# A change to a kernel

A Trainium2 kernel in raw Bass. Each change is traced through the code before it is run; then its result is given, and at the end why.

## The inputs

From the reference program:

~~~python
kernel_name = 'mk_xattn_seq_d4_seqx_r8_cc8a64'
~~~

The reference program's inputs, by name, type and shape:

~~~text
x: float32 [2, 512, 128]
ctx_1024: float32 [2, 77, 128]
L0_xattn_ln1_g: float32 [128]
L0_xattn_ln1_b: float32 [128]
L0_xattn_ln2_g: float32 [128]
L0_xattn_ln2_b: float32 [128]
L0_xattn_ln3_g: float32 [128]
L0_xattn_ln3_b: float32 [128]
L0_xattn_a1_wq: float32 [128, 128]
L0_xattn_a1_wk: float32 [128, 128]
L0_xattn_a1_wv: float32 [128, 128]
L0_xattn_a1_wo: float32 [128, 128]
L0_xattn_a1_bo: float32 [128]
L0_xattn_a2_wq: float32 [128, 128]
L0_xattn_a2_wk: float32 [128, 128]
L0_xattn_a2_wv: float32 [128, 128]
L0_xattn_a2_wo: float32 [128, 128]
L0_xattn_a2_bo: float32 [128]
L0_xattn_ff_w1: float32 [128, 1024]
L0_xattn_ff_b1: float32 [1024]
L0_xattn_ff_w2: float32 [512, 128]
L0_xattn_ff_b2: float32 [128]
L0_xattn_d_q1: float32 [1]
L0_xattn_d_k1: float32 [1]
L0_xattn_d_v1: float32 [1]
L0_xattn_d_w1: float32 [1]
L0_xattn_d_q2: float32 [1]
L0_xattn_d_k2: float32 [1]
L0_xattn_d_v2: float32 [1]
L0_xattn_d_w2: float32 [1]
L1_xattn_Wq: float32 [128, 128]
L1_xattn_bq: float32 [128]
L1_xattn_Wk: float32 [128, 128]
L1_xattn_bk: float32 [128]
L1_xattn_Wv: float32 [128, 128]
L1_xattn_bv: float32 [128]
L1_xattn_Wo: float32 [128, 128]
L1_xattn_ln_gamma: float32 [128]
L1_xattn_ln_beta: float32 [128]
L2_xattn_sa_wq: float32 [128, 128]
L2_xattn_sa_wk: float32 [128, 128]
L2_xattn_sa_wv: float32 [128, 128]
L2_xattn_sa_wo: float32 [128, 128]
L2_xattn_ca_wq: float32 [128, 128]
L2_xattn_ca_wk: float32 [128, 128]
L2_xattn_ca_wv: float32 [128, 128]
L2_xattn_ca_wo: float32 [128, 128]
L2_xattn_ff_w1: float32 [512, 128]
L2_xattn_ff_b1: float32 [512]
L2_xattn_ff_w2: float32 [128, 512]
L2_xattn_ff_b2: float32 [128]
L2_xattn_ln1_g: float32 [128]
L2_xattn_ln1_b: float32 [128]
L2_xattn_ln2_g: float32 [128]
L2_xattn_ln2_b: float32 [128]
L2_xattn_ln3_g: float32 [128]
L2_xattn_ln3_b: float32 [128]
L3_xattn_Wq: float32 [128, 128]
L3_xattn_bq: float32 [128]
L3_xattn_Wk: float32 [128, 128]
L3_xattn_bk: float32 [128]
L3_xattn_Wv: float32 [128, 128]
L3_xattn_bv: float32 [128]
L3_xattn_gamma: float32 [128]
L3_xattn_beta: float32 [128]
~~~

## The kernel

This version passes the check below. Parts that the changes do not touch are left out, as marked.

~~~python
from contextlib import ExitStack
import concourse.bass as bass
from concourse import mybir
F32 = mybir.dt.float32
BF16 = mybir.dt.bfloat16
F16 = mybir.dt.float16
ALU = mybir.AluOpType
ACT = mybir.ActivationFunctionType
AX_X = mybir.AxisListType.X
P = 128
B = 2
SEQ = 512
CTX = 77
D = 128
QT = SEQ // P
NT = B * QT
H0, DH0 = 16, 8
FF0 = 512
FF2 = 512
PAD = 32
# ... lines 21 to 28 left out
COLS = ["L0_ln1_g", "L0_ln1_b", "L0_ln2_g", "L0_ln2_b", "L0_ln3_g", "L0_ln3_b",
        "L1_bq", "L1_bk", "L3_bq", "L3_bk"]
ROWS = ["L0_a1_bo", "L0_a2_bo", "L0_ff_b2", "L1_bv", "L1_ln_gamma", "L1_ln_beta",
        "L2_ln1_g", "L2_ln1_b", "L2_ln2_g", "L2_ln2_b", "L2_ln3_g", "L2_ln3_b", "L2_ff_b2",
        "L3_bv", "L3_gamma", "L3_beta"]
DELTAS = ["d_q1", "d_k1", "d_v1", "d_w1", "d_q2", "d_k2", "d_v2", "d_w2"]
class Signal:
    def __init__(self, sem, book, name):
        self.sem, self.book, self.name, self.count = sem, book, name, 0
    def tick(self, event, by=1):
        self.count += by
        self.book[(self.name, event)] = self.count
        return self.sem, by
    def at(self, event):
        return self.sem, self.book[self.name, event] if self.book.get("full") else 1
    def last(self):
        return self.sem, self.count
class Layer:
    def __init__(self, name, w, heads, self_attention, causal, scale, q_bias=None, k_bias=None, v_bias=None,
                 out=True):
        self.name, self.w, self.H, self.dh = name, w, heads, D // heads
        self.self_attention, self.causal, self.scale = self_attention, causal, scale
        self.q_bias, self.k_bias, self.v_bias, self.out = q_bias, k_bias, v_bias, out
        self.groups = heads // 4
        self.keys = SEQ if self_attention else CTX
        self.key_tiles = QT if self_attention else 1
        self.key_rows = min(self.keys, P)
        per = 2 if self_attention else 8
        self.units = [(t, list(range(h, h + per))) for h in range(0, heads, per) for t in range(QT)]
        self.tiles = [(g, k, j) for g in range(self.groups) for k in range(self.key_tiles) for j in range(4)]
A1 = Layer("a1", ("L0_a1_wq", "L0_a1_wk", "L0_a1_wv", "L0_a1_wo"), 16, True, False, 8 ** -0.5)
A2 = Layer("a2", ("L0_a2_wq", "L0_a2_wk", "L0_a2_wv", "L0_a2_wo"), 16, False, False, 8 ** -0.5)
# ... lines 61 to 66 left out
QUANT_LAYERS = [A1, A2]
DEBUG = False
def first_of(layers, L, b, steps):
    n = 0
    for M in layers:
        if M is L:
            return n + b * len(steps(M))
        n += B * len(steps(M))
# ... lines 75 to 79 left out
def weave(threads):
# ... lines 81 to 83 left out
    while live:
        i = min((t for t in live if t not in waiting), key=lambda t: (clock[t], t))
        step = next(threads[i], None)
        if step is None:
            live.discard(i)
        elif isinstance(step, tuple):
# ... lines 90 to 96 left out
            elif lock in holder:
# ... lines 98 to 102 left out
def build(nc, book, x, ctx_t, weights, ff1, ff2, ff2b, cols, bias_cols, rows, deltas, ident_c, selector_c,
          masks_c, head_mask_c, out):
    with ExitStack() as ctx:
# ... lines 106 to 109 left out
        def signal(name):
            return Signal(ctx.enter_context(nc.semaphore(name)), book, name)
        W = sb("W", [P, len(WEIGHTS), D])
        W1 = sb("W1", [P, 2 * FF0])
        W2 = sb("W2", [P, FF0 // P, D])
        W3 = sb("W3", [P, FF2])
        W4 = sb("W4", [P, FF2 // P, D])
        C = sb("C", [P, len(COLS)])
        BC = sb("BC", [P, 2 * FF0 // P + FF2 // P])
        R_ = sb("Rrows", [P, len(ROWS), D])
        DL = sb("DL", [P, len(DELTAS)])
        IDF = sb("IDF", [P, P])
        IDB = sb("IDB", [P, P], BF16)
        IDH = sb("IDH", [P, P], F16)
# ... lines 124 to 126 left out
        QS_ = sb("QSc", [P, 2, 8])
        HALF = sb("HALF", [P, 8])
        X = sb("X", [P, NT, D])
        N = sb("N", [P, NT, D])
        HT = sb("HT", [P, B, SEQ])
        CT = sb("CT", [P, B * CTX])
# ... lines 133 to 136 left out
        QI = sb("QI", [P, B, SEQ], BF16)
        KI = sb("KI", [P, B, SEQ], BF16)
        BIG = sb("BIG", [P, B, H0, SEQ], BF16)
        BIG2 = sb("BIG2", [P, B, H0, SEQ], BF16)
        KBD = BIG
        KBC = sb("KBC", [P, B, H0, CTX], BF16)
        VI = sb("VI", [P, B, QT, D], BF16)
        VC = sb("VC", [P, B, D], BF16)
        NR = 3
        MX = sb("MX", [P, NR, 8])
        NM0 = sb("NM0", [P, NR, 8])
        Z = sb("Z", [P, NR, 8])
        RZ = sb("RZ", [P, NR, 8])
        RW = sb("RW", [P, NR, 8])
        EB = sb("EB", [P, 8, SEQ])
        E = EB[:, 0:2 * NR, :].rearrange("p (r i) c -> p r i c", i=2)
        PQ = sb("PQ", [P, NR, 2, SEQ], F16)
        PT = sb("PT", [P, 2, 2 * SEQ], BF16)
        OT = sb("OT", [P, B, SEQ])
# ... lines 156 to 159 left out
        KS = BIG2
        QS = BIG
        V1 = sb("V1", [P, B, QT, H0, PAD])
# ... lines 163 to 165 left out
        MT = sb("MT", [P, B, SEQ], BF16)
        OP = sb("OP", [P, B, 4, SEQ])
        RD = sb("RD", [P, NT, H0])
        GE = EB[:, 6:8, :]
        AG = OP
        RB = [psum(f"RB{i}", [P, 2, SEQ]) for i in range(2)]
        TB = [psum(f"TB{i}", [P, SEQ]) for i in range(2)]
        PV = psum("PVb", [P, SEQ])
# ... lines 174 to 181 stand in the diff
        stored = signal("stored")
        rows_transposed = signal("rows_transposed")
        projected = signal("projected")
        scores_ready = signal("scores_ready")
        probs_transposed = signal("probs_transposed")
        values_summed = signal("values_summed")
        output_projected = signal("output_projected")
# ... lines 189 to 202 left out
        maxima_ready = signal("maxima_ready")
        reciprocal_ready = signal("reciprocal_ready")
        probs_taken = signal("probs_taken")
        attention_rows = signal("attention_rows")
        split_begun = signal("split_begun")
        parts_ready = signal("parts_ready")
        values_ready = signal("values_ready")
        row_maxima_ready = signal("row_maxima_ready")
        shift_parts_ready = signal("shift_parts_ready")
        hidden_taken = signal("hidden_taken")
# ... lines 213 to 225 stand in the diff
        padding_set = signal("padding_set")
        padding_zeroed = signal("padding_zeroed")
        def col(name):
            i = COLS.index(name)
            return C[:, i:i + 1]
        def row(name, tiles):
            i = ROWS.index(name)
            return R_[:, i:i + 1, :].to_broadcast([P, tiles, D])
        def weight(name):
            return W[:, WEIGHTS.index(name), :]
        def tiles_of(b):
# ... lines 237 to 242 stand in the diff
        def whole_thread(b, f):
            yield from f.start(b)
            yield from f.pre_norm("ln1", b)
            yield from f.quantised_attention(A1, 0, b)
            yield from f.output(A1, b, "L0_a1_bo")
            yield from f.pre_norm("ln2", b)
            yield from f.quantised_attention(A2, 1, b)
            yield from f.output(A2, b, "L0_a2_bo")
# ... lines 251 to 265 left out
            yield from f.output(CA, b, None)
            yield from f.post_norm(CA.name, b, "L2_ln2_g", "L2_ln2_b", "std")
            yield from f.mlp("ff2", b, False)
            yield from f.post_norm("ff2n", b, "L2_ln3_g", "L2_ln3_b", "std")
            yield from f.queries(L3, b, "ff2n")
            yield from f.float_attention(L3, b)
            yield from f.post_norm(L3.name, b, "L3_gamma", "L3_beta", 1e-6)
# ... lines 273 to 300 stand in the diff
                dram, dst = parts_dram[w, L.name, b], QS if w == "q" else KS
                n = SEQ if w == "q" else L.keys
                sp.wait_ge(*parts_ready.at((w, L.name, b)))
                sp.dma_start(dram[:, :, 0:n].rearrange("t p c -> p t c"), PARTS[:, i, :, 0:n]).then_inc(
                    *parts_in_dram[w, b].tick(L.name, 16))
                if w == "q" and L is L1:
                    sp.wait_ge(*stack_cleared.at(b))
                if w == "k" and L is L1:
                    sp.wait_ge(*constants_set.at("all"))
                sp.wait_ge(*parts_in_dram[w, b].at(L.name))
                for block_no, part in enumerate(Q_PARTS if w == "q" else K_PARTS):
                    src = dram[part, :, 0:n].rearrange("(h d) c -> d h c", d=L.dh)
                    sp.dma_start(dst[block_no * L.dh:(block_no + 1) * L.dh, b, 0:L.H, 0:n], src).then_inc(
# ... lines 314 to 330 left out
            def output(L, b, bias):
# ... lines 332 to 350 left out
            def float_attention(L, b):
# ... lines 352 to 361 left out
                for pair in range(QT // 2):
                    yield T_RETURN
            def post_norm(name, b, gamma, beta, kind):
                yield T_STATS
                yield T_ROOT
                if name == L3.name:
                    out_v = out.rearrange("(t p) d -> p t d", p=P)
                    nc.sync.wait_ge(*residual_ready.at((name, b)))
                    nc.sync.dma_start(out_v[:, tiles_of(b), :], X[:, tiles_of(b), :]).then_inc(
                        *stored.tick("all", 16))
                yield T_SCALE
        @block.sync
        def _(sp):
            weave([whole_thread(b, Sync) for b in range(B)])
            sp.wait_ge(*stored.at("all"))
        class Tensor:
            mb_read = None
            rb_read = [None, None]
            rb_turn = 0
            tb_read = [None, None]
# ... lines 382 to 389 stand in the diff
                    pe.wait_ge(*Tensor.mb_read)
                for t in range(QT):
                    last = pe.transpose(MB[:, t * P:(t + 1) * P], src[:, b * QT + t, :], IDF[:, :])
                last.then_inc(*rows_transposed.tick((name, b)))
                Tensor.mb_read = rows_taken.at((name, b))
            def pre_norm(name, b):
                yield T_STATS
# ... lines 397 to 401 left out
            def project(what, L, b, src, width, reader):
                pe = nc.tensor
                pe.wait_ge(*Tensor.mb_read)
                pe.matmul(MB[:, 0:width], weight(L.w["qk".index(what)]), src, start=True, stop=True).then_inc(
                    *projected.tick((what, L.name, b)))
                Tensor.mb_read = reader
            def project_values(L, b, reader):
                pe = nc.tensor
                pe.wait_ge(*Tensor.mb_read)
                if L.self_attention:
                    for t in range(QT):
                        last = pe.matmul(MB[:, t * P:(t + 1) * P], HT[:, b, t * P:(t + 1) * P], weight(L.w[2]),
                                         start=True, stop=True)
                else:
                    last = pe.matmul(MB[0:CTX, 0:D], CT[:, b * CTX:(b + 1) * CTX], weight(L.w[2]), start=True,
                                     stop=True)
                last.then_inc(*projected.tick(("v", L.name, b)))
# ... lines 419 to 426 stand in the diff
                Tensor.project("k", L, b, src, L.keys, quantised.at(("k", L.name, b)))
                yield T_PROJECT
                yield T_SPREAD
                Tensor.project("q", L, b, HT[:, b, :], SEQ, quantised.at(("q", L.name, b)))
                yield T_PROJECT
                Tensor.project_values(L, b, quantised.at(("v", L.name, b)))
                yield T_PROJECT
                yield TAKE, "passes"
                yield TAKE, "row passes"
                base, count = unit_base(L, b), len(L.units)
                pe.wait_ge(*keys_spread.at((L.name, b)))
                pe.wait_ge(*quantised.at(("v", L.name, b)))
                for u in range(count + 4):
# ... lines 440 to 456 stand in the diff
                        if Tensor.tb_read[g % 2]:
                            pe.wait_ge(*Tensor.tb_read[g % 2])
                        th = TB[g % 2][:, :].bitcast(F16)
                        width = P if L.self_attention else CTX
                        for i in range(2):
                            for j in range(4):
                                m = 4 * i + j
                                last = pe.transpose(th[0:L.key_rows, m * P:(m + 1) * P],
                                                    PQ[:, g % NR, i, j * width:(j + 1) * width], IDH[:, :])
                        last.then_inc(*probs_transposed.tick(g))
                        Tensor.tb_read[g % 2] = probs_taken.at(g)
                    if u >= 4:
                        g = base + u - 4
                        t, heads = L.units[u - 4]
# ... lines 471 to 474 left out
                        for m, h in enumerate(heads):
                            o = PV[:, t * P + h * DH0:t * P + (h + 1) * DH0]
                            if L.self_attention:
                                for j in range(QT):
                                    c = (QT * m + j) * P
                                    last = pe.matmul(o, ptv[:, c:c + P], VI[:, b, j, h * DH0:(h + 1) * DH0],
                                                     start=(j == 0), stop=(j == QT - 1))
                            else:
                                last = pe.matmul(o, ptv[0:CTX, m * P:(m + 1) * P],
                                                 VC[0:CTX, b, h * DH0:(h + 1) * DH0], start=True, stop=True)
# ... lines 485 to 489 left out
            def output(L, b, bias):
# ... lines 491 to 496 left out
                for t in range(QT):
# ... lines 498 to 502 left out
            def mlp(name, b, gated):
                pe = nc.tensor
                w1, w2 = (W1, W2) if gated else (W3, W4)
                if not gated:
                    pe.wait_ge(*residual_ready.at((CA.name, b)))
                    Tensor.transpose_rows("ff2_x", b, X)
                yield TAKE, "passes"
                pe.wait_ge(*rows_taken.at(("ln3" if gated else "ff2_x", b)))
                for c in range(4):
                    slot = c % 2
                    if Tensor.tb_read[slot]:
                        pe.wait_ge(*Tensor.tb_read[slot])
# ... lines 515 to 518 left out
                    pe.matmul(TB[slot][:, :], w1[:, c * P:(c + 1) * P], HT[:, b, :], start=True,
                              stop=True).then_inc(*hidden_ready.tick((name, b, c)))
                    Tensor.tb_read[slot] = hidden_taken.at((name, b, c))
# ... lines 522 to 525 left out
                for t in range(QT):
# ... lines 527 to 532 left out
            def keys_values(L, b):
                src = HT[:, b, :] if L.self_attention else CT[:, b * CTX:(b + 1) * CTX]
                Tensor.project("k", L, b, src, L.keys, split_begun.at(("k", L.name, b)))
# ... lines 536 to 538 left out
            def queries(L, b, source):
                nc.tensor.wait_ge(*residual_ready.at((source, b)))
                Tensor.transpose_rows(L.name + "_x", b, X)
# ... lines 542 to 548 left out
            def score_tile(L, b, n):
# ... lines 550 to 554 left out
                slot = gn % 2
                pe.wait_ge(*Tensor.tb_read[slot])
                o = TB[slot][0:kn, lo:SEQ]
                pe.matmul(o, KS[:, b, h, k * P:k * P + kn], QS[:, b, h, lo:SEQ], start=True, stop=False)
                last = pe.matmul(o, SEL[:, h, 0:kn], MT[:, b, lo:SEQ], start=False, stop=not L.causal)
                if L.causal:
                    last = pe.matmul(TB[slot][0:kn, lo:lo + P], IDB[:, 0:kn], MASK[:, 1, :], start=False, stop=True)
                last.then_inc(*shifted_scores_ready.tick(gn))
                Tensor.tb_read[slot] = tile_exp_ready.at(gn)
            def value_tile(L, b, n):
# ... lines 565 to 572 left out
                pe.matmul(PV[PAD * j:PAD * (j + 1), lo:SEQ], V1[:, b, k, 4 * g + j, :], EB[:, gn % 8, lo:SEQ],
                          start=(k == 0), stop=(k == L.key_tiles - 1), skip_group_check=True).then_inc(
                    *values_added.tick(gn))
            def float_attention(L, b):
# ... lines 577 to 580 left out
                for u, (t, heads) in enumerate(L.units):
                    slot = Tensor.rb_turn = 1 - Tensor.rb_turn
                    pe.wait_ge(*Tensor.rb_read[slot])
                    for m, h in enumerate(heads):
                        q = QS[:, b, h, t * P:(t + 1) * P]
                        if L.self_attention:
                            w = (t + 1) * P
                            pe.matmul(RB[slot][:, m, 0:w], q, KS[:, b, h, 0:w], start=True, stop=False)
                            last = pe.matmul(RB[slot][:, m, t * P:w], IDB[:, :], MASK[:, 0, :], start=False,
                                             stop=True)
                        else:
                            o = RB[slot][:, m // 4, (m % 4) * CTX:(m % 4 + 1) * CTX]
                            masked = L.causal and t == 0
                            last = pe.matmul(o, q, KS[:, b, h, 0:CTX], start=True, stop=not masked)
                            if masked:
                                last = pe.matmul(o, IDB[:, :], MASK[:, 0, 0:CTX], start=False, stop=True)
                    last.then_inc(*row_scores_ready.tick((L.name, b, u)))
                    Tensor.rb_read[slot] = row_maxima_ready.at((L.name, b, u))
# ... lines 599 to 604 left out
                for t in range(QT):
                    last = pe.transpose(mb[:, t * P:(t + 1) * P], SP[:, b * QT + t, :], IDB[:, :])
# ... lines 607 to 621 left out
                for pair in range(QT // 2):
                    slot = Tensor.rb_turn = 1 - Tensor.rb_turn
                    pe.wait_ge(*Tensor.rb_read[slot])
                    for i in range(2):
                        t = 2 * pair + i
                        for g in range(L.groups):
                            last = pe.transpose(RB[slot][:, i, g * P:(g + 1) * P], OP[:, b, g, t * P:(t + 1) * P],
                                                IDF[:, :])
                    last.then_inc(*rows_returned.tick((L.name, b, pair)))
                    Tensor.rb_read[slot] = attention_rows.at((L.name, b, pair))
# ... lines 632 to 635 left out
                yield T_SCALE
        @block.tensor
        def _(pe):
            weave([whole_thread(b, Tensor) for b in range(B)])
        class Vector:
            parts_left = {}
            rb_turn = 0
# ... lines 643 to 649 stand in the diff
                        dve.reciprocal(s[:, 0:4], d)
                        dve.tensor_tensor(s[:, 6:7], d[:, 2:3], d[:, 3:4], ALU.mult)
                        dve.tensor_tensor(s[:, 4:5], d[:, 0:1], d[:, 1:2], ALU.mult).then_inc(*dve_link.tick(0))
                        dve.wait_ge(*dve_link.last())
                        dve.tensor_scalar(s[:, 4:5], s[:, 4:5], A1.scale, None, ALU.mult).then_inc(*dve_link.tick(0))
# ... lines 655 to 663 stand in the diff
                    last = dve.bn_stats(ST[:, t, :], X[:, t, :])
                last.then_inc(*dve_link.tick(0))
                dve.wait_ge(*dve_link.last())
                for t in range(b * QT, (b + 1) * QT):
                    last = dve.bn_aggr(MV[:, t, :], ST[:, t, :])
                last.then_inc(*dve_link.tick(0))
                dve.wait_ge(*dve_link.last())
                ts = tiles_of(b)
                var = MV[:, ts, 1:2].rearrange("p t o -> p (t o)")
                if kind == "std":
                    dve.tensor_scalar(VE[:, ts], var, D / (D - 1.0), None, ALU.mult).then_inc(
                        *variance_ready.tick((name, b)))
                else:
                    dve.tensor_scalar(VE[:, ts], var, kind, None, ALU.add).then_inc(*variance_ready.tick((name, b)))
            def scale_rows(b):
                dve = nc.vector
                for t in range(b * QT, (b + 1) * QT):
                    last = dve.tensor_scalar(N[:, t, :], X[:, t, :], MV[:, t, 0:1], RS[:, t:t + 1], ALU.subtract,
# ... lines 682 to 687 stand in the diff
                nc.vector.wait_ge(*root_ready.at((name, b)))
                Vector.scale_rows(b).then_inc(*rows_normalised.tick((name, b)))
                yield T_SCALE
                yield T_TAKE
            def post_norm(name, b, gamma, beta, kind):
                dve, ts = nc.vector, tiles_of(b)
                if name == L3.name:
                    dve.tensor_tensor(X[:, ts, :], X[:, ts, :], N[:, ts, :], ALU.add).then_inc(*dve_link.tick(0))
# ... lines 696 to 707 left out
                dve.tensor_tensor(N[:, ts, :], N[:, ts, :], row(gamma, QT), ALU.mult).then_inc(*dve_link.tick(0))
                dve.wait_ge(*dve_link.last())
                dve.tensor_tensor(X[:, ts, :], N[:, ts, :], row(beta, QT), ALU.add).then_inc(
# ... lines 711 to 713 left out
            def quantise(dst, src, recip, event):
                dve = nc.vector
                dve.wait_ge(*projected.at(event))
                k, n = src.shape[0], src.shape[-1]
                dve.tensor_scalar(T1[0:k, 0:n], src, recip[0:k], MAGIC, ALU.mult, ALU.add).then_inc(*dve_link.tick(0))
                dve.wait_ge(*dve_link.last())
                dve.tensor_scalar(T2[0:k, 0:n], T1[0:k, 0:n], MAGIC - 128.0, MAGIC + 127.0, ALU.max,
                                  ALU.min).then_inc(*dve_link.tick(0))
                dve.wait_ge(*dve_link.last())
                dve.tensor_scalar(dst, T2[0:k, 0:n], MAGIC, None, ALU.subtract).then_inc(*quantised.tick(event))
# ... lines 724 to 730 stand in the diff
                for h in range(H0):
                    dst = KBD[:, b, h, :] if L.self_attention else KBC[:, b, h, :]
                    last = dve.tensor_scalar(dst, KI[:, b, 0:L.keys], HM[:, h:h + 1], None, ALU.mult)
                last.then_inc(*keys_spread.tick((L.name, b)))
                yield T_SPREAD
                Vector.quantise(QI[:, b, :], MB[:, :], s[:, 0:1], ("q", L.name, b))
                yield T_PROJECT
# ... lines 738 to 740 left out
                else:
                    Vector.quantise(VC[0:CTX, b, :], MB[0:CTX, 0:D], s[:, 2:3], ("v", L.name, b))
                yield T_PROJECT
                yield TAKE, "passes"
                yield TAKE, "row passes"
                base, count = unit_base(L, b), len(L.units)
                nh = len(L.units[0][1])
# ... lines 748 to 756 stand in the diff
                            ins = dve.tensor_reduce(MX[:, g % NR, 0:8].rearrange("p (i j) -> p i j", i=2),
                                                    RB[g % 2][:, :, 0:4 * CTX].rearrange("p i (j c) -> p i j c", j=4),
                                                    AX_X, ALU.max)
# ... lines 760 to 766 stand in the diff
                    if 3 <= u < count + 3:
                        g = base + u - 3
                        dve.wait_ge(*probs_transposed.at(g))
                        if g >= 2:
                            dve.wait_ge(*values_summed.at(g - 2))
                        kn = L.key_rows
                        dve.tensor_scalar(PT[0:kn, g % 2, :], TB[g % 2][0:kn, :].bitcast(F16), ROUND_HALF + 255.0,
                                          ROUND_HALF, ALU.min, ALU.subtract).then_inc(*probs_taken.tick(g))
                    yield T_QUANT_UNIT[L.name]
                dve.wait_ge(*values_summed.at(base + count - 1))
                dve.tensor_scalar(N[:, tiles_of(b), :], PV[:, :].rearrange("p (t d) -> p t d", t=QT), s[:, 6:7],
                                  None, ALU.mult).then_inc(*attention_rows.tick((L.name, b)))
                yield GIVE, "row passes"
                yield GIVE, "passes"
            def add(event, b, bias):
                dve, ts = nc.vector, tiles_of(b)
                mb = MB[:, :].rearrange("p (t d) -> p t d", t=QT)
                dve.tensor_tensor(X[:, ts, :], X[:, ts, :], mb, ALU.add).then_inc(*output_added.tick(event))
                dve.wait_ge(*output_added.last())
                if bias:
                    dve.tensor_tensor(X[:, ts, :], X[:, ts, :], row(bias, QT), ALU.add).then_inc(*dve_link.tick(0))
# ... lines 788 to 793 stand in the diff
            def mlp(name, b, gated):
                dve, ts = nc.vector, tiles_of(b)
                yield TAKE, "passes"
                for c in range(4):
                    dve.wait_ge(*hidden_ready.at((name, b, c)))
                    if gated:
                        dve.wait_ge(*gelu_ready.at((name, b, c)))
                        ins = dve.scalar_tensor_tensor(out=AG[:, b, c, :], in0=TB[c % 2][:, :], scalar=BC[:, c:c + 1],
                                                       in1=GE[:, c % 2, :], op0=ALU.add, op1=ALU.mult)
                    else:
                        o = 2 * FF0 // P + c
                        ins = dve.tensor_scalar(AG[:, b, c, :], TB[c % 2][:, :], BC[:, o:o + 1], 0.0, ALU.add,
                                                ALU.max)
                    ins.then_inc(*hidden_taken.tick((name, b, c)))
# ... lines 808 to 811 left out
                if gated:
                    dve.tensor_tensor(X[:, ts, :], X[:, ts, :], row("L0_ff_b2", QT), ALU.add).then_inc(
# ... lines 814 to 816 left out
            def split(L, w, b, bias):
# ... lines 818 to 823 left out
                dve.tensor_scalar(x32, MB[:, 0:n], bias if bias is not None else 0.0, None, ALU.add).then_inc(
# ... lines 825 to 836 left out
            def keys_values(L, b):
# ... lines 838 to 842 left out
                if L.self_attention:
                    ins = dve.tensor_copy(V1[:, b, :, :, 0:L.dh],
                                          MB[:, :].rearrange("p (t h d) -> p t h d", t=QT, h=L.H))
                else:
                    src = MB[0:CTX, 0:D].rearrange("p (h d) -> p h d", h=L.H)
                    dst = V1[0:CTX, b, 0, 0:L.H, 0:L.dh]
                    if L.v_bias:
                        bias = R_[0:CTX, ROWS.index(L.v_bias), :].rearrange("p (h d) -> p h d", h=L.H)
                        ins = dve.tensor_tensor(dst, src, bias, ALU.add)
                    else:
                        ins = dve.tensor_copy(dst, src)
                ins.then_inc(*values_ready.tick((L.name, b)))
# ... lines 855 to 862 left out
            def float_attention(L, b):
                dve, ts = nc.vector, tiles_of(b)
                yield TAKE, "row passes"
                for u, (t, heads) in enumerate(L.units):
                    dve.wait_ge(*row_scores_ready.at((L.name, b, u)))
                    nm = NM[:, b * QT + t, heads[0]:heads[-1] + 1]
                    slot = Vector.rb_turn = 1 - Vector.rb_turn
                    if L.self_attention:
                        ins = dve.tensor_reduce(nm, RB[slot][:, :, 0:(t + 1) * P], AX_X, ALU.max, negate=True)
                    else:
                        ins = dve.tensor_reduce(nm.rearrange("p (i j) -> p i j", i=2),
                                                RB[slot][:, :, 0:4 * CTX].rearrange("p i (j c) -> p i j c", j=4),
                                                AX_X, ALU.max, negate=True)
                    ins.then_inc(*row_maxima_ready.tick((L.name, b, u)))
# ... lines 877 to 894 left out
                for pair in range(QT // 2):
                    dve.wait_ge(*rows_returned.at((L.name, b, pair)))
                    slot = Vector.rb_turn = 1 - Vector.rb_turn
                    src = RB[slot][:, :, 0:L.H * PAD].rearrange("p i (h c) -> p i h c", c=PAD)
                    tp = slice(b * QT + 2 * pair, b * QT + 2 * pair + 2)
                    dve.reciprocal(RD[:, tp, 0:L.H].rearrange("p i (h o) -> p i h o", o=1),
                                   src[:, :, :, L.dh:L.dh + 1]).then_inc(*dve_link.tick(0))
                    dve.wait_ge(*dve_link.last())
                    for i in range(2):
                        t = b * QT + 2 * pair + i
                        ins = dve.tensor_tensor(N[:, t, :].rearrange("p (h d) -> p h d", h=L.H), src[:, i, :, 0:L.dh],
                                                RD[:, t, 0:L.H].rearrange("p (h o) -> p h o", o=1)
                                                .to_broadcast([P, L.H, L.dh]), ALU.mult)
                    ins.then_inc(*attention_rows.tick((L.name, b, pair)))
                    attention_rows.tick((L.name, b), 0)
                    yield T_RETURN
                dve.wait_ge(*attention_rows.last())
        @block.vector
# ... lines 913 to 922 stand in the diff
                if gain:
                    ins = act.activation(dst, MB[:, :], ACT.Identity, bias=col(offset), scale=col(gain))
                else:
                    ins = act.copy(dst, MB[:, :])
                ins.then_inc(*rows_taken.tick((name, b)))
            def pre_norm(name, b):
# ... lines 929 to 931 left out
                Scalar.take_rows(name, b, HT[:, b, :], "L0_" + name + "_g", "L0_" + name + "_b")
# ... lines 933 to 937 left out
            def quantised_attention(L, n, b):
                act = nc.scalar
                yield T_PROJECT
                yield T_SPREAD
                yield T_PROJECT
                yield T_PROJECT
                yield TAKE, "passes"
# ... lines 945 to 965 stand in the diff
            def output(L, b, bias):
                Scalar.take_rows(L.name + "_o", b, OT[:, b, :])
                yield T_TAKE
                yield T_ADD
            def mlp(name, b, gated):
                act = nc.scalar
                if not gated:
                    Scalar.take_rows("ff2_x", b, HT[:, b, :])
                yield TAKE, "passes"
                act.wait_ge(*loaded_rest.at("all"))
                for c in range(4):
                    if gated:
# ... lines 978 to 982 left out
                        o = FF0 // P + c
                        act.activation(GE[:, c % 2, :], PV[:, :], ACT.Gelu, bias=BC[:, o:o + 1]).then_inc(
# ... lines 985 to 991 left out
            def queries(L, b, source):
                Scalar.take_rows(L.name + "_x", b, HT[:, b, :])
                yield T_TAKE
                yield T_SPLIT
                if L.self_attention:
                    yield from Scalar.keys_values(L, b)
# ... lines 998 to 1003 left out
            def float_attention(L, b):
# ... lines 1005 to 1014 left out
                base = tile_base(L, b)
                if L is L1 and b == 0:
                    act.wait_ge(*probs_rounded.at(unit_base(A2, B - 1) + len(A2.units) - 1))
                    act.wait_ge(*hidden_taken.at(("ff0", B - 1, 3)))
                for n in range(len(L.tiles) + 4):
                    if n < len(L.tiles):
                        g, k, j = L.tiles[n]
                        gn = base + n
# ... lines 1023 to 1026 left out
                        act.activation(EB[0:kn, gn % 8, lo:SEQ], TB[gn % 2][0:kn, lo:SEQ], ACT.Exp,
                                       scale=L.scale).then_inc(*tile_exp_ready.tick(gn))
                    m = n - 4
                    if m >= 0 and (m + 1) % (4 * L.key_tiles) == 0:
                        Scalar.take_group(L, b, m // (4 * L.key_tiles))
                    yield T_TILE[L.name]
                yield GIVE, "passes"
                for pair in range(QT // 2):
                    yield T_RETURN
        @block.scalar
        def _(act):
            weave([whole_thread(b, Scalar) for b in range(B)])
        class Pool:
            def start(b):
                pool = nc.gpsimd
                if b == 0:
# ... lines 1043 to 1049 stand in the diff
                e = HALF[:, 0:QT] if power < 0 else HALF[:, QT:2 * QT]
                pool.tensor_tensor(RS[:, ts], VE[:, ts], e, ALU.pow).then_inc(*root_ready.tick((name, b)))
            def pre_norm(name, b):
# ... lines 1053 to 1059 stand in the diff
                    pool.memset(BIG2[:, :, :, :].bitcast(F32), 0.0).then_inc(*constants_set.tick("all"))
                    pool.wait_ge(*constants_set.last())
                yield T_ROOT
                yield T_SCALE
                yield T_TAKE
            def post_norm(name, b, gamma, beta, kind):
                yield T_STATS
                Pool.root(name, b, 0.5 if kind == "std" else -0.5)
                yield T_ROOT
                yield T_SCALE
            def quantised_attention(L, n, b):
                pool = nc.gpsimd
                yield T_PROJECT
                yield T_SPREAD
                yield T_PROJECT
                yield T_PROJECT
                yield TAKE, "passes"
                yield TAKE, "row passes"
                base, count = unit_base(L, b), len(L.units)
                nh = len(L.units[0][1])
# ... lines 1080 to 1092 stand in the diff
                        pool.wait_ge(*reciprocal_ready.at(g))
                        pool.tensor_scalar(RW[:, r, 0:nh], RZ[:, r, 0:nh], QS_[:, n, 3:4], 1.0, ALU.mult,
                                           ALU.mult).then_inc(*factor_ready.tick(g))
                        pool.wait_ge(*factor_ready.last())
                        if g >= NR:
                            pool.wait_ge(*probs_transposed.at(g - NR))
                        for i in range(nh):
                            bank, at = i // per_bank, (i % per_bank) * L.keys
                            ins = pool.tensor_scalar(PQ[:, r, bank, at:at + L.keys], E[:, r, bank, at:at + L.keys],
                                                     RW[:, r, i:i + 1], ROUND_HALF, ALU.mult, ALU.add)
                        ins.then_inc(*probs_rounded.tick(g))
                    yield T_QUANT_UNIT[L.name]
# ... lines 1105 to 1111 stand in the diff
                yield T_ADD
            def mlp(name, b, gated):
                yield TAKE, "passes"
                for c in range(4):
                    yield T_CHUNK
                yield GIVE, "passes"
                yield T_MLP_OUT
            def keys_values(L, b):
                pool = nc.gpsimd
                if L is not L1:
# ... lines 1122 to 1135 left out
            def float_attention(L, b):
# ... lines 1137 to 1146 left out
                for pair in range(QT // 2):
                    yield T_RETURN
        @block.gpsimd
        def _(pool):
            weave([whole_thread(b, Pool) for b in range(B)])
def kernel(**inputs):
# ... lines 1153 to 1162 left out
    ff1 = np.concatenate([arr("L0_xattn_ff_w1"), arr("L2_xattn_ff_w1").T], axis=1)
    ff2 = arr("L0_xattn_ff_w2").reshape(FF0 // P, P, D).transpose(1, 0, 2)
    ff2b = arr("L2_xattn_ff_w2").T.reshape(FF2 // P, P, D).transpose(1, 0, 2)
    cols = np.stack([named(n) for n in COLS], axis=1)
    bias_cols = np.concatenate([arr("L0_xattn_ff_b1").reshape(-1, P), arr("L2_xattn_ff_b1").reshape(-1, P)]).T
    rows = np.stack([named(n) for n in ROWS])[None]
    deltas = np.concatenate([arr("L0_xattn_" + n).reshape(-1) for n in DELTAS])[None]
# ... lines 1170 to 1176 left out
    given = {
        "x": arr("x").reshape(B * SEQ, D), "ctx_t": arr("ctx_1024").reshape(B * CTX, D).T, "weights": weights,
        "ff1": ff1, "ff2": ff2, "ff2b": ff2b, "cols": cols, "bias_cols": bias_cols, "rows": rows,
        "deltas": deltas, "ident_c": ident, "selector_c": selector, "masks_c": masks, "head_mask_c": head_mask,
# ... lines 1181 to 1183 left out
    for _ in range(2):
# ... lines 1185 to 1187 left out
        out = nc.dram_tensor("out", (B * SEQ, D), F32, kind="ExternalOutput").ap()
# ... lines 1189 to 1191 left out
    return got.results[0]["out"].reshape(B, SEQ, D)
~~~

## The check

Each version is built for the chip and then run in the instruction-level simulator with its race detector on. The run must end, and the outputs must be finite and agree with the reference within bounds. A version can fail by a data race, a semaphore race, a deadlock, NaN or inf, wrong values, a read of memory that it has not written, or a refusal by the build. The simulator fills memory that was never written with NaN and refuses most reads of bytes that still belong to an earlier tile. The race detector takes semaphore waits and drains, with what follows from them, as order. Queue order serves between TensorE's matmuls and transposes, except in the row-tile case below; on another engine it does not order a compute instruction's write after an earlier compute instruction's read, whatever the distance. It also counts as data races, when nothing orders them, two engines on one PSUM bank and 32-partition quadrant, reads included; two matmuls from different row tiles of one tiling mode into one bank and quadrant; and two Pool instructions in which different Q7 cores both read or both write the same 16 partitions, the cores being counted from each operand's start partition. A wait on an engine's compute instruction covers its earlier compute instructions. Most reads of SBUF or PSUM bytes last written under another tensor's name are refused, padding included.

## Change 1, to the kernel above

~~~diff
--- before.py
+++ after.py
@@ -174,8 +174,10 @@
         MB = psum("MBb", [P, SEQ])
         parts_dram = {(w, L.name, b): nc.dram_tensor(f"{w}_parts_{L.name}_{b}", [3, P, SEQ], BF16).ap()
                       for w in "qk" for L in FLOAT_LAYERS for b in range(B)}
-        loaded_x = signal("loaded_x")
+        loaded_x = [signal(f"loaded_x{b}") for b in range(B)]
+        loaded_small = signal("loaded_small")
         loaded_first = signal("loaded_first")
+        loaded_rows = signal("loaded_rows")
         loaded_rest = signal("loaded_rest")
         parts_in_dram = {(w, b): signal(f"{w}_parts_in_dram{b}") for w in "qk" for b in range(B)}
         stacked = {(w, b): signal(f"{w}_stacked{b}") for w in "qk" for b in range(B)}
@@ -213,13 +215,13 @@
         dve_link = signal("dve_link")
         rows_taken = signal("rows_taken")
         exp_ready = signal("exp_ready")
+        shift_ready = signal("shift_ready")
         gelu_ready = signal("gelu_ready")
         shift_taken = signal("shift_taken")
         tile_exp_ready = signal("tile_exp_ready")
         group_taken = signal("group_taken")
         constants_set = signal("constants_set")
         root_ready = signal("root_ready")
-        shift_ready = signal("shift_ready")
         factor_ready = signal("factor_ready")
         probs_rounded = signal("probs_rounded")
         stack_cleared = signal("stack_cleared")
@@ -237,6 +239,7 @@
             return slice(b * QT, (b + 1) * QT)
         T_STATS, T_ROOT, T_SCALE, T_TAKE, T_PROJECT, T_SPREAD, T_ADD = 2.0, 1.3, 1.0, 1.5, 2.5, 4.0, 2.5
         T_QUANT_UNIT = {A1.name: 1.8, A2.name: 3.3}
+        T_START = [0.1, 18.0]
         T_SPLIT, T_STACK, T_CHUNK, T_MLP_OUT, T_SHIFT, T_RETURN = 3.0, 7.0, 3.0, 4.0, 1.0, 1.2
         T_MAX_UNIT = {L1.name: 0.8, SA.name: 1.1, CA.name: 0.8, L3.name: 0.8}
         T_TILE = {L1.name: 0.6, SA.name: 0.45, CA.name: 0.6, L3.name: 0.6}
@@ -273,28 +276,28 @@
         block = ctx.enter_context(nc.Block())
         class Sync:
             def start(b):
+                def load(dst, src, sig):
+                    nc.sync.dma_start(dst, src).then_inc(*sig.tick("all", 16))
+                xv = x.rearrange("(t p) d -> p t d", p=P)
+                load(X[:, tiles_of(b), :], xv[:, tiles_of(b), :], loaded_x[b])
                 if b == 0:
-                    def load(dst, src, sig):
-                        nc.sync.dma_start(dst, src).then_inc(*sig.tick("all", 16))
-                    xv = x.rearrange("(t p) d -> p t d", p=P)
-                    load(X[:, 0:QT, :], xv[:, 0:QT, :], loaded_x)
-                    load(C[:, :], cols, loaded_x)
-                    load(IDF[:, :], ident_c, loaded_x)
-                    load(DL[:, :], deltas.partition_broadcast(P).rearrange("p a n -> p (a n)"), loaded_x)
-                    load(X[:, QT:, :], xv[:, QT:, :], loaded_x)
+                    load(IDF[:, :], ident_c, loaded_small)
+                    load(C[:, :], cols, loaded_small)
+                    load(DL[:, :], deltas.partition_broadcast(P).rearrange("p a n -> p (a n)"), loaded_small)
                     load(W[:, 0:4, :], weights[:, 0:4, :], loaded_first)
                     load(HM[:, :], head_mask_c, loaded_first)
-                    load(CT[:, :], ctx_t, loaded_first)
-                    load(R_[:, :, :], rows.partition_broadcast(P).rearrange("p a n d -> p (a n) d"), loaded_first)
+                else:
+                    load(R_[:, :, :], rows.partition_broadcast(P).rearrange("p a n d -> p (a n) d"), loaded_rows)
+                    load(CT[:, :], ctx_t, loaded_rest)
                     load(W[:, 4:, :], weights[:, 4:, :], loaded_rest)
                     load(W1[:, :], ff1[:, 0:2 * FF0], loaded_rest)
-                    load(W3[:, :], ff1[:, 2 * FF0:], loaded_rest)
                     load(W2[:, :, :], ff2, loaded_rest)
-                    load(W4[:, :, :], ff2b, loaded_rest)
                     load(BC[:, :], bias_cols, loaded_rest)
                     load(SEL[:, :, :], selector_c, loaded_rest)
+                    load(W3[:, :], ff1[:, 2 * FF0:], loaded_rest)
+                    load(W4[:, :, :], ff2b, loaded_rest)
                     load(MASK[:, :, :], masks_c, loaded_rest)
-                yield 0.1
+                yield T_START[b]
             def stack(L, w, b):
                 sp = nc.sync
                 i = "qk".index(w)
@@ -382,8 +385,8 @@
             pv_read = None
             def start(b):
                 if b == 0:
-                    nc.tensor.wait_ge(*loaded_x.at("all"))
-                yield 0.1
+                    nc.tensor.wait_ge(*loaded_small.at("all"))
+                yield T_START[b]
             def transpose_rows(name, b, src):
                 pe = nc.tensor
                 if Tensor.mb_read:
@@ -419,8 +422,9 @@
                 Tensor.mb_read = reader
             def quantised_attention(L, n, b):
                 pe = nc.tensor
-                pe.wait_ge(*loaded_first.at("all"))
-                if L is A2:
+                if L is A1:
+                    pe.wait_ge(*loaded_first.at("all"))
+                else:
                     pe.wait_ge(*loaded_rest.at("all"))
                 pe.wait_ge(*rows_taken.at(("ln1" if L is A1 else "ln2", b)))
                 src = HT[:, b, :] if L.self_attention else CT[:, b * CTX:(b + 1) * CTX]
@@ -440,17 +444,19 @@
                     if u < count:
                         t, heads = L.units[u]
                         slot = (base + u) % 2
-                        if Tensor.rb_read[slot]:
-                            pe.wait_ge(*Tensor.rb_read[slot])
                         q = QI[:, b, t * P:(t + 1) * P]
                         for i in range(2):
+                            if u >= 2:
+                                pe.wait_ge(*exp_ready.at((base + u - 2, i)))
+                            elif Tensor.rb_read[slot]:
+                                pe.wait_ge(*Tensor.rb_read[slot])
                             if L.self_attention:
-                                last = pe.matmul(RB[slot][:, i, :], q, KBD[:, b, heads[i], :], start=True, stop=True)
+                                ins = pe.matmul(RB[slot][:, i, :], q, KBD[:, b, heads[i], :], start=True, stop=True)
                             else:
-                                last = pe.matmul(RB[slot][:, i, 0:4 * CTX], q,
-                                                 KBC[:, b, heads[4 * i]:heads[4 * i] + 4, :], start=True, stop=True)
-                        last.then_inc(*scores_ready.tick(base + u))
-                        Tensor.rb_read[slot] = exp_ready.at(base + u)
+                                ins = pe.matmul(RB[slot][:, i, 0:4 * CTX], q,
+                                                KBC[:, b, heads[4 * i]:heads[4 * i] + 4, :], start=True, stop=True)
+                            ins.then_inc(*scores_ready.tick((base + u, i)))
+                        Tensor.rb_read[slot] = exp_ready.at((base + u, 1))
                     if 3 <= u < count + 3:
                         g = base + u - 3
                         pe.wait_ge(*probs_rounded.at(g))
@@ -643,7 +649,7 @@
             def start(b):
                 dve = nc.vector
                 if b == 0:
-                    dve.wait_ge(*loaded_x.at("all"))
+                    dve.wait_ge(*loaded_small.at("all"))
                     for n in range(2):
                         d = DL[:, 4 * n:4 * n + 4]
                         s = QS_[:, n, :]
@@ -655,9 +661,7 @@
                         dve.wait_ge(*dve_link.last())
                         dve.tensor_scalar(s[:, 5:6], s[:, 4:5], -1.0, None, ALU.mult).then_inc(
                             *scalars_ready.tick(n))
-                    dve.tensor_copy(IDB[:, :], IDF[:, :])
-                    dve.tensor_copy(IDH[:, :], IDF[:, :])
-                yield 0.1
+                yield T_START[b]
             def statistics(name, b, kind):
                 dve = nc.vector
                 for t in range(b * QT, (b + 1) * QT):
@@ -682,6 +686,8 @@
                                              ALU.mult)
                 return last
             def pre_norm(name, b):
+                if name == "ln1":
+                    nc.vector.wait_ge(*loaded_x[b].at("all"))
                 Vector.statistics(name, b, 1e-5)
                 yield T_STATS
                 yield T_ROOT
@@ -724,7 +730,10 @@
                 dve.wait_ge(*quantised.last())
             def quantised_attention(L, n, b):
                 dve = nc.vector
-                dve.wait_ge(*loaded_first.at("all"))
+                if L is A1 and b == 0:
+                    dve.tensor_copy(IDB[:, :], IDF[:, :])
+                    dve.tensor_copy(IDH[:, :], IDF[:, :])
+                    dve.wait_ge(*loaded_first.at("all"))
                 s = QS_[:, n, :]
                 Vector.quantise(KI[:, b, 0:L.keys], MB[:, 0:L.keys], s[:, 1:2], ("k", L.name, b))
                 yield T_PROJECT
@@ -748,9 +757,9 @@
                 for u in range(count + 4):
                     if u < count:
                         g = base + u
-                        dve.wait_ge(*scores_ready.at(g))
                         if g >= NR:
                             dve.wait_ge(*shift_ready.at(g - NR))
+                        dve.wait_ge(*scores_ready.at((g, 1)))
                         if L.self_attention:
                             ins = dve.tensor_reduce(MX[:, g % NR, 0:2], RB[g % 2][:, :, :], AX_X, ALU.max)
                         else:
@@ -760,7 +769,7 @@
                         ins.then_inc(*maxima_ready.tick(g))
                     if 1 <= u <= count:
                         g = base + u - 1
-                        dve.wait_ge(*exp_ready.at(g))
+                        dve.wait_ge(*exp_ready.at((g, 1)))
                         if g >= NR:
                             dve.wait_ge(*factor_ready.at(g - NR))
                         dve.reciprocal(RZ[:, g % NR, 0:nh], Z[:, g % NR, 0:nh]).then_inc(*reciprocal_ready.tick(g))
@@ -788,6 +797,8 @@
                     dve.wait_ge(*dve_link.last())
             def output(L, b, bias):
                 yield T_TAKE
+                if L is A1 and b == 0:
+                    nc.vector.wait_ge(*loaded_rows.at("all"))
                 nc.vector.wait_ge(*output_projected.at((L.name, b)))
                 Vector.add((L.name, b), b, bias)
                 yield T_ADD
@@ -913,10 +924,11 @@
         def _(dve):
             weave([whole_thread(b, Vector) for b in range(B)])
         class Scalar:
+            scale = {}
             def start(b):
                 if b == 0:
-                    nc.scalar.wait_ge(*loaded_x.at("all"))
-                yield 0.1
+                    nc.scalar.wait_ge(*loaded_small.at("all"))
+                yield T_START[b]
             def take_rows(name, b, dst, gain=None, offset=None):
                 act = nc.scalar
                 act.wait_ge(*rows_transposed.at((name, b)))
@@ -945,21 +957,28 @@
                 yield TAKE, "row passes"
                 base, count = unit_base(L, b), len(L.units)
                 per_bank = len(L.units[0][1]) // 2
-                act.wait_ge(*scalars_ready.at(n))
+                if b == 0:
+                    act.wait_ge(*scalars_ready.at(n))
+                    Scalar.scale[n] = act.alloc_register(f"scale{n}")
+                    act.reg_load(Scalar.scale[n], QS_[0:1, n, 4:5].bitcast(mybir.dt.int32))
                 for u in range(count + 4):
                     if u < count:
                         g = base + u
                         r = g % NR
-                        act.wait_ge(*shift_ready.at(g))
+                        act.wait_ge(*maxima_ready.at(g))
+                        act.activation(NM0[:, r, 0:2 * per_bank], MX[:, r, 0:2 * per_bank], ACT.Copy,
+                                       scale=QS_[:, n, 5:6]).then_inc(*shift_ready.tick(g))
+                        act.wait_ge(*shift_ready.last())
                         if g >= NR:
                             act.wait_ge(*probs_rounded.at(g - NR))
                             act.wait_ge(*reciprocal_ready.at(g - NR))
                         for i in range(2 * per_bank):
                             bank, at = i // per_bank, (i % per_bank) * L.keys
                             ins = act.activation(E[:, r, bank, at:at + L.keys], RB[g % 2][:, bank, at:at + L.keys],
-                                                 ACT.Exp, bias=NM0[:, r, i:i + 1], scale=QS_[:, n, 4:5],
+                                                 ACT.Exp, bias=NM0[:, r, i:i + 1], scale=Scalar.scale[n],
                                                  accum_out=Z[:, r, i:i + 1])
-                        ins.then_inc(*exp_ready.tick(g))
+                            if i % per_bank == per_bank - 1:
+                                ins.then_inc(*exp_ready.tick((g, bank)))
                     yield T_QUANT_UNIT[L.name]
                 yield GIVE, "row passes"
                 yield GIVE, "passes"
@@ -1043,7 +1062,7 @@
                     pool.memset(HALF[:, 0:QT], -0.5)
                     pool.memset(HALF[:, QT:2 * QT], 0.5).then_inc(*constants_set.tick("powers"))
                     pool.wait_ge(*constants_set.last())
-                yield 0.1
+                yield T_START[b]
             def root(name, b, power):
                 pool, ts = nc.gpsimd, tiles_of(b)
                 pool.wait_ge(*variance_ready.at((name, b)))
@@ -1053,7 +1072,7 @@
                 pool = nc.gpsimd
                 yield T_STATS
                 Pool.root(name, b, -0.5)
-                if name == "ln1" and b == 1:
+                if name == "ln1" and b == 0:
                     pool.memset(EB[:, :, :], 0.0)
                     pool.memset(SP[:, :, :], 0.0)
                     pool.memset(V1[:, :, :, :, :], 0.0)
@@ -1080,13 +1099,6 @@
                 per_bank = nh // 2
                 pool.wait_ge(*scalars_ready.at(n))
                 for u in range(count + 4):
-                    if u < count:
-                        g = base + u
-                        pool.wait_ge(*maxima_ready.at(g))
-                        if g >= NR:
-                            pool.wait_ge(*exp_ready.at(g - NR))
-                        pool.tensor_scalar(NM0[:, g % NR, 0:nh], MX[:, g % NR, 0:nh], QS_[:, n, 5:6], 1.0, ALU.mult,
-                                           ALU.mult).then_inc(*shift_ready.tick(g))
                     if 1 <= u <= count:
                         g = base + u - 1
                         r = g % NR
@@ -1105,7 +1117,7 @@
                 yield GIVE, "row passes"
                 yield GIVE, "passes"
                 if L is A1:
-                    pool.wait_ge(*scores_ready.at(base + count - 1))
+                    pool.wait_ge(*scores_ready.at((base + count - 1, 1)))
                     pool.memset(BIG[:, b, :, :].bitcast(F32), 0.0).then_inc(*stack_cleared.tick(b))
             def output(L, b, bias):
                 yield T_TAKE
~~~

### Trace

1. Hunks, in order.
 - Signals: `loaded_x` becomes two semaphores; `loaded_small` and `loaded_rows` are new; `shift_ready` is only declared earlier.
 - `T_START = [0.1, 18.0]` delays batch 1's queue position.
 - Sync.start: loads of X, IDF, C, DL, W, HM, R_, CT, W1..W4, BC, SEL, MASK are regrouped.
 - Tensor.start waits for `loaded_small`. Tensor A1 waits for `loaded_first`, A2 for `loaded_rest`.
 - Tensor scores: waits and increments per bank of RB, keys `(g, i)`.
 - Vector: start, IDB/IDH copies, X wait, `loaded_rows` wait, keys `(g, 1)`.
 - Scalar: computes NM0 from MX itself, loads the scale into a register, ticks `exp_ready` per bank.
 - Pool: the memsets of EB, SP, V1, BIG2 move from `b == 1` to `b == 0`; the NM0 block and its waits are removed; the BIG clear waits on `(last, 1)`.

2. Loads. `loaded_x[b]` gets 16 from one DMA and Vector waits for it before `bn_stats` of ln1. Tensor's first transpose reads N, which Vector writes later, and IDF, which is in `loaded_small` (3 x 16 = 48, waited in full). C is in the same group and Scalar waits for it. W[:, 0:4] and HM are in `loaded_first` (32). Vector waits for it in A1 of batch 0 only; batch 1 follows on that queue, after a passed wait. These close on full counts, as the Trainium skill's DMA page requires (only the full total means that the data landed).

3. CT moved to `loaded_rest`. Its printed readers are Tensor projections of A2 and later layers, and A2 begins with `pe.wait_ge(*loaded_rest.at("all"))`. R_ moved to `loaded_rows`; the first user is `Vector.add` in A1's output for batch 0, after its new wait. Batch 1 cannot reach its output first, since the locks are taken at clock 17.4 by batch 0 and at 18 or later by batch 1. Closed.

4. IDB/IDH. Vector waited for `loaded_small` in start, so reading IDF is ordered. Tensor first reads IDH at u = 3, after `keys_spread`, a Vector increment that follows both copies. Closed.

5. Scores per bank. A1, batch 0: base 0. u = 0 and 1 find no earlier reader. At u = 2, slot 0, i = 0: Tensor waits for `exp_ready((0, 0))`, then overwrites bank 0 of RB[0]. Could Vector still be reducing both banks of RB[0]? Scalar's exp of g = 0 waits for `maxima_ready.at(0)`, so that read has ended. Scalar may be reading bank 1 of RB[0] meanwhile, which is another bank. Bank 1 waits for `(0, 1)`. At u = 31 the waits are `(29, 0)` and `(29, 1)`, same slot. The reduce waits for `(g, 1)`, whose matmul follows bank 0's. For A2, per_bank is 4: ticks come at i = 3 and 7, two per g, matching the keys. Closed.

6. NM0 and MX. At g = 3 Scalar rewrites NM0 slot 0, read by its own exps of g = 0. Is that write ordered after those reads? It waits for `maxima_ready(3)`, which needs `scores_ready((3, 1))`, which needs `exp_ready((1, 1))`, which covers g = 0's exps. Ordered. MX slot 0 is rewritten at g = 3 after `shift_ready(0)`, a Scalar increment. NM0 is read after `act.wait_ge(*shift_ready.last())`. Z slot reuse waits for `reciprocal_ready(g - 3)`. Closed.

7. Register scale. `reg_load` of QS_[0:1, n, 4:5] comes after `scalars_ready.at(n)`, and the value is the same in every partition because DL is broadcast. Batch 1 reuses the register, and its A1 and A2 follow batch 0's on the lock. Whether `activation` takes a raw register as scale is not settled by printed lines; the Trainium skill does not say. This remains a small build risk.

8. Moved memset. Pool, batch 0: `Pool.root(name, b, -0.5)` increments `root_ready`, then `pool.memset(EB[:, :, :], 0.0)` and the rest, then `constants_set`. E is `EB[:, 0:2 * NR, :]`, so it names the bytes of EB slots 0 to 5. Scalar writes E for g = 0, 1, 2. Which wait orders those writes after the memset of EB?
 - Before the change Scalar waited for `shift_ready.at(g)`, a Pool increment issued behind Pool's memsets in batch 0's attention, so it covered them.
 - After it, for g = 0 Scalar waits for `scalars_ready` (Vector), `maxima_ready` (Vector) and `shift_ready` (Scalar itself). The waits on `probs_rounded` and `reciprocal_ready` need `g >= NR`.

9. Indirect paths for g = 0. `maxima_ready(0)` follows `scores_ready((0, 1))`, which follows `keys_spread` and `quantised` (Vector), then `rows_taken`, `rows_transposed`, `rows_normalised`, and `root_ready(("ln1", 0))` on Pool. That increment precedes the memset, so it does not cover it. Vector's wait for `factor_ready` needs `g >= NR`. No Pool increment after the memset is in this chain.
 - Can batch 1's ln1 help? Batch 0 reaches unit 0 at 0.1 + 2 + 1.3 + 1 + 1.5 + 2.5 + 4 + 2.5 + 2.5 = 17.4, and units 1 and 2 at 19.2 and 21.0. Batch 1's start ends at 18.0, its statistics step at 20.0, its root at 21.3 and its scaling at 22.3, where Scalar takes its rows. So Scalar's exps of g = 0, 1, 2 are queued before it can wait on anything that depends on batch 1's root.
 - Left-out lines: Scalar's pre_norm has three before `take_rows`, the room of its three yields; Vector's 738 to 740 are the room of the VI quantise branch. A wait on `constants_set` there cannot be seen, and nothing printed suggests one.

10. Result at g = 0: Scalar's Exp writes EB[:, 0, :] and EB[:, 1, :], and Pool's memset writes all of EB, unordered. At g = 3 `probs_rounded(0)` does cover the memset, but slots 0 to 5 have all been written by then. In time the memset may well finish first, since the projections take several microseconds, so values could come out right; the detector counts order, not time.

11. Remaining places. SP, V1 and BIG2 serve the later float layers. Those come after waits on Pool work such as `probs_rounded`. The BIG clear waits for `scores_ready((base + 31, 1))`, Tensor's last reader of KBD. Closed.

12. Weighing. The certain item is the lost order between Pool's memset of EB and Scalar's first three groups of Exp writes, from dropping the Pool-made `shift_ready` while the memset sits after `root_ready`. It holds on every schedule. The register operand is a lesser build risk. The forecast is a data race on EB.

Verdict before the run: it fails with a data race (chance of passing: 12 in 100).

### Result

The version failed with a data race.

~~~text
RaceCondition: Single-core race (core 0)
WRITE(EB) without proper synchronization with prior op WRITE(EB) which is Pool instruction #9, but this WRITE is only synchronized with Pool instructions through #8.
Prior Instruction I-7962 :  PL Memset out=[dt.float32@EB_set:[[4096, 128], [1, 4096]]] mode=Const constant=0 
Current Instruction I-6540 : ACT Activation wait:S[shift_ready]>=1 out=[dt.float32@EB_set:[[4096, 128], [1, 512]], dt.float32@Z_set:[[24, 128], [1, 1]]] in=[dt.float32@RB0_set:[[1024, 128], [1, 512]], dt.float32@NM0_set:[[24, 128], [1, 1]], R[Activation_scale0], 0] func=ActivationFunctionType.Exp  update:S[exp_ready]++1
~~~

## Trying a fix

Step 8 found this: Pool instruction #9 is its `EB` memset, and the order reached through #8 ends at the preceding root. The Activation's `shift_ready` count 1 is Scalar's own. Scalar needs `constants_set` "all", a Pool increment behind all four memsets.

~~~diff
--- before.py
+++ after.py
@@ -959,4 +959,5 @@
                 per_bank = len(L.units[0][1]) // 2
                 if b == 0:
+                    act.wait_ge(*constants_set.at("all"))
                     act.wait_ge(*scalars_ready.at(n))
                     Scalar.scale[n] = act.alloc_register(f"scale{n}")
~~~

Scalar's first `Exp` now follows the `BIG2` memset's increment, which covers the `EB` memset issued before it. Pool reaches that increment without needing anything from Scalar's attention, so no cycle of waits arises. Reuse of `NM0`, `MX`, `RW` and the banks of `RB` recounts as ordered. What remains is a second fault in left-out lines, chiefly around the regrouped loads or the register scale, which at least the build accepted. Chance of passing: 83 in 100.

The patched version passed the check.

The pass confirms that the added wait orders Scalar's writes after the clear of `EB`; the patched version was not run on a chip. It cures the fault. It gives up the overlap of batch 0's first shift and `Exp` with the clears of `SP`, `V1` and `BIG2`, since `constants_set` "all" stands on the last of them. An increment on the `EB` memset itself would be narrower. In A2 the wait adds nothing.

## Why change 1 failed

The rule that decides is the check's: a wait on an engine's compute instruction covers its earlier compute instructions, not later ones. In the passing kernel batch 1's ln1 clear was queued on Pool ahead of batch 0's first Pool-made shift, which therefore covered it. A chip has the same hazard: the Trainium skill's overview says engines run in parallel and are ordered only by semaphores, so late zeros could erase exponentials. Whether the timing would expose it was not run.

The trace in hindsight. The forecast was right. Steps 8 and 9 decided it, and both hold. The clock sums recount correctly (17.4, 19.2 and 21.0 for batch 0; 18.0, 20.0, 21.3 and 22.3 for batch 1), as do the 32 units and six `E` slots.

Step 9 partly rested on left-out lines in Scalar's `pre_norm` and Vector's value branch; the message shows that they hold no covering wait. Step 7's doubt is settled for the build and the simulator: the patched version keeps the register operand and passes. Step 10's remark that the values could come out right on timing was not run. Step 11's closure of `SP`, `V1` and `BIG2` is consistent with the pass, though the added wait now orders Scalar after those clears too.

To carry over. When a per-step operation moves from one engine to another, list what else the old engine's increment covered, such as a buffer clear queued before it. Check each first read or write of that buffer by another engine, above all in the trips before the ring-reuse waits begin.
